# A change to a kernel

A Trainium2 kernel in raw Bass. Each change is traced through the code before it is run; then its result is given, and at the end why.

## The inputs

From the reference program:

~~~python
kernel_name = 'mk_sandwich_d1_jaxref_r8_e312d3'
~~~

The reference program's inputs, by name, type and shape:

~~~text
L0_attn_x: float32 [16, 256, 128]
L0_attn_W_qkv: float32 [128, 384]
L0_attn_b_qkv: float32 [384]
L0_attn_W_out: float32 [128, 128]
L0_attn_b_out: float32 [128]
L0_ffn_Wfc_s: float32 [128, 512]
L0_ffn_bfc_s: float32 [512]
L0_ffn_Wproj_s: float32 [512, 128]
L0_ffn_bproj_s: float32 [128]
L0_ffn_Wr: float32 [128, 8]
L0_ffn_Wfc: float32 [8, 128, 512]
L0_ffn_bfc: float32 [8, 512]
L0_ffn_Wproj: float32 [8, 512, 128]
L0_ffn_bproj: float32 [8, 128]
~~~

## The kernel

This version passes the check below. Parts that the changes do not touch are left out, as marked.

~~~python
from contextlib import ExitStack
import concourse.bass as bass
from concourse import mybir
F32 = mybir.dt.float32
F32R = mybir.dt.float32r
BF16 = mybir.dt.bfloat16
I32 = mybir.dt.int32
U32 = mybir.dt.uint32
ALU = mybir.AluOpType
ACT = mybir.ActivationFunctionType
AX = mybir.AxisListType
D = 128
L = 256
NB = 16
N = NB * L
NBLK = N // 128
NS = NB // 2
NE = 8
HC = 4
TS = 256
ES = N + TS
NT = (2 * N + NE * (TS - 1)) // TS
XR = 130
EW = 512 + 4 + 128 + 512
PADBITS = 1.0
NFT = 4
FSTEP = {3: 0, 5: 1, 7: 2, 9: 3, 11: 4, 13: 5, 14: 6, 15: 7}
# ... lines 28 to 30 left out
W_QKV, W_OUT, W_R, W_1, W_B1, W_2, W_B2 = 0, 384, 512, 520, 1032, 1036, 1548
W_N = W_B2 + 128
# ... lines 33 to 35 left out
    def need(self, kind, i, per=1):
        v = (i + 1) * per
        if i >= 0 and self.seen.get(kind, 0) < v:
            self.e.wait_ge(self.sems[kind], v)
            self.seen[kind] = v
    def done(self, ins, kind, by=1):
        ins.then_inc(self.sems[kind], by)
# ... lines 43 to 46 left out
def build(nc, ctx, x, cst, tok, wpk, brow, epk, out):
    def sb(name, shape, dt=F32):
        return ctx.enter_context(nc.sbuf_tensor(name, shape, dt))
# ... lines 50 to 58 left out
    WP = sb("WP", [128, W_N])
    EP = sb("EP", [128, NE * EW])
# ... lines 61 to 73 left out
    RS = [sb(f"RS{i}", [128, 2]) for i in range(2)]
    NM = [sb(f"NM{i}", [128, 2]) for i in range(2)]
# ... lines 76 to 101 left out
    XS = [sb(f"XS{i}", [128, 4, 2, XR]) for i in range(3)]
    XA = sb("XA", [128, NB, 256])
# ... lines 104 to 106 left out
    LG = [sb(f"LG{i}", [128, 4, 8]) for i in range(2)]
# ... lines 108 to 125 left out
    TCM = sb("TCM", [128, NT, 8])
    TCW = sb("TCW", [128, NT, 8])
    TE = sb("TE", [128, NT])
    TSU = sb("TSU", [128, NT])
    TJ = sb("TJ", [128, NT])
    TR = sb("TR", [128, NT])
    TP_ = sb("TP_", [128, 8])
    TRI = sb("TRI", [128, NT], I32)
    TWI = sb("TWI", [128, NT], I32)
    TPI = sb("TPI", [128, 8], I32)
# ... lines 136 to 142 stand in the diff
    YG += [t[:, :, :, :].rearrange("p b c d -> p (b c d)")[:, 0:1024] for t in XS[0:2]]
    YG = [t.rearrange("p (b c d) -> p b c d", b=4, c=2) for t in YG]
    ST4 = [sb(f"ST4{i}", [128, 4, 6]) for i in range(2)]
    MV4 = [sb(f"MV4{i}", [128, 4, 2]) for i in range(2)]
    VE4 = [sb(f"VE4{i}", [128, 4]) for i in range(2)]
# ... lines 148 to 151 left out
    P = [ctx.enter_context(nc.psum_tensor(f"P{i}", [128, 512], F32)) for i in range(8)]
# ... lines 153 to 161 left out
    sem("st1", "ag1", "ve1", "r1", "nm1", "xn", "xt", "xT", "qk", "vp", "rl", "E", "V", "F", "KV")
    sem("kc", "cu", "s0", "qt", "qT", "sbm", "in", "dm", "dr", "de", "rc", "pm", "nr", "n1", "a")
    sem("at", "aT", "o", "sq", "ve2", "r2", "x1", "st3", "ag3", "ve3", "r3", "nm3", "xs", "x2t", "hi", "lg")
    sem("f1", "g", "f2", "sh")
    sem("lgc", "mx", "mi", "dg", "ge", "g1a", "g1", "g2", "if", "mk", "ms", "mc", "rk", "rb", "pd", "sl", "si", "aux", "sc0", "sc1", "sc2")
    sem("ne", "t1", "t2", "tc", "tle", "tcc", "tcm", "tcw", "te", "tsu", "tj", "tr", "tl", "dpad")
    sem(*[f"xg{i}" for i in range(NX)], "w1h", "w1l", "bt", "bxt", "bhi", "blo", "b1", "bg", "b2", "yb", "ys")
# ... lines 169 to 178 left out
    with nc.Block() as block:
        @block.sync
        def _(e):
# ... lines 182 to 188 left out
            for i in range(NE):
                e.dma_start(EP[:, i * EW:(i + 1) * EW], epk[:, i, :]).then_inc(sems[f"dep{i}"], 16)
# ... lines 191 to 194 left out
            for i in range(NE):
                r = e.value_load(TPI[0:1, i:i + 1], min_val=0, max_val=NE * ES - TS)
                e.dma_start(xd[bass.ds(r, TS), :].rearrange("(j p) c -> p j c", p=128), PAD[:, :, :])\
# ... lines 198 to 201 left out
            for t in range(NT):
# ... lines 203 to 208 left out
                e.dma_start(XG[k][:, :, :], xd[bass.ds(r, TS), :].rearrange("(j p) c -> p j c", p=128))\
                    .then_inc(sems[f"xg{k}"], 16)
            for i in range(3):
                q.need(f"sy{i}", (NT - 1 - i) // 3, 32)
# ... lines 213 to 220 left out
        def _(e):
            q = Eng(e, sems)
            e.dma_start(BR[:, :], brow).then_inc(sems["dbr"], 16)
            e.dma_start(WP[:, 0:512], wpk[:, 0:512]).then_inc(sems["dwp"], 16)
            e.dma_start(WP[:, 512:W_N], wpk[:, 512:W_N]).then_inc(sems["dwf"], 16)
            e.dma_start(TOK[:, :], tok).then_inc(sems["dtok"], 16)
            def xn(i):
                q.need("nm1", i)
                q.need("xt", i - 2)
                for j in range(2):
                    m = e.activation(XN[i % 2][:, j, :], X[:, 2 * i + j, :], ACT.Identity,
                                     bias=NM[i % 2][:, j:j + 1], scale=RS[i % 2][:, j:j + 1])
                q.done(m, "xn")
            def xT(i):
                q.need("xt", i)
# ... lines 236 to 249 stand in the diff
                q.done(e.activation(V[i % 2][:, :, :], P[2][:, 0:256].rearrange("p (j n) -> p j n", j=2), ACT.Copy),
                       "V")
            def qT(i):
                q.need("qt", i)
                q.need("in", i - 1)
                q.done(e.activation(QT[:, :], P[0][:, 0:128], ACT.Copy), "qT")
            def aT(i):
                q.need("at", i)
                q.need("o", i - 2)
                q.done(e.activation(AT[i % 2][:, :, :], P[0][:, 0:256].rearrange("p (j t) -> p j t", j=2), ACT.Copy),
                       "aT")
            def sq(i):
                q.need("o", i)
                q.need("ve2", i - 2)
                for j in range(2):
                    if i or j:
                        q.need("sq", 2 * i + j - 1)
                    q.done(e.activation(SQ[:, :], P[6][:, j * 128:(j + 1) * 128], ACT.Square,
                                        accum_out=SS[i % 2][:, j:j + 1]), "sq")
            def xs(i):
                s = i // 2
                q.need("nm3", i)
                if s >= 3:
                    q.need(f"sc{s % 3}", s // 3 - 1, 128)
                for j in range(2):
                    m = e.activation(XS[s % 3][:, (2 * i + j) % 4, :, 0:128],
                                     X[:, 2 * i + j, :].unsqueeze(1).broadcast_to([128, 2, 128]), ACT.Identity,
                                     bias=NM3[i % 2][:, j:j + 1], scale=R3[i % 2][:, j:j + 1])
# ... lines 278 to 284 stand in the diff
                q.done(e.activation(GE[s % 2][:, :], DG[s % 2][:, :], ACT.Exp), "ge")
            def gelu(i, half, bank):
                q.need("f2", i - 2)
                for c in (2 * half, 2 * half + 1):
                    q.need("f1", 4 * i + c | 1)
                    q.done(e.activation(H[i % 2][:, c, :], P[bank][:, (c % 2) * 256:(c % 2) * 256 + 256],
                                        ACT.Gelu_apprx_tanh, bias=WP[:, W_B1 + c:W_B1 + c + 1]), "g")
            def sh(i, bank):
                q.need("f2", i)
                q.done(e.activation(SH[:, 2 * i:2 * i + 2, :], P[bank][:, 0:256].rearrange("p (j n) -> p j n", j=2),
                                    ACT.Copy), "sh")
            def rtile_hi(t):
# ... lines 297 to 300 left out
                q.done(e.activation(XH[t % 3][:, :], P[5 * (t % 2)][:, 0:256], ACT.Copy), "bhi")
            def rtile_gelu(t):
                q.need("b2", t - 2)
                if t < 2:
                    q.need("f2", NB - NFT - 1)
                q.need("bt", t)
                for c in range(HC):
# ... lines 308 to 314 stand in the diff
                    q.need(f"sy{t % 3}", t // 3 - 1, 32)
                for j in range(2):
# ... lines 317 to 344 stand in the diff
                sh(i, 2)
            rtile_hi(0)
            rtile_hi(1)
            rtile_gelu(0)
            for t in range(NT):
                if t + 2 < NT:
                    rtile_hi(t + 2)
                if t + 1 < NT:
                    rtile_gelu(t + 1)
                rtile_ys(t)
            def zn(g):
                q.need("nm4", g)
                q.need("ou", g - 2)
                for j in range(4):
                    m = e.activation(ZN[g % 2][:, j, :], SH[:, 4 * g + j, :], ACT.Identity,
                                     bias=NM4[g % 2][:, j:j + 1], scale=R4[g % 2][:, j:j + 1])
                q.done(m, "zn")
            gelu(NB - NFT, 0, 1)
            gelu(NB - NFT, 1, 2)
            g = 0
            for i in range(NB - NFT, NB):
                if i + 1 < NB:
                    b = 1 + 2 * ((i + 1 - NB + NFT) % 2)
                    gelu(i + 1, 0, b)
                    gelu(i + 1, 1, b + 1)
                sh(i, 6 + (i % 2))
# ... lines 371 to 376 left out
        def _(e):
# ... lines 378 to 384 left out
            def setup():
# ... lines 386 to 392 left out
                cw(e.tensor_scalar(WP[:, W_QKV:W_QKV + 128], WP[:, W_QKV:W_QKV + 128], s, None, ALU.mult), False)
                cw(e.tensor_scalar(BR[:, 0:128], BR[:, 0:128], s, None, ALU.mult))
                cw(e.tensor_scalar(BR[:, 0:256], BR[:, 0:256], 1e-4, None, ALU.add))
                cw(e.tensor_reduce(WM[:, 0:1], WP[:, W_OUT:W_OUT + 128], AX.X, ALU.add))
                cw(e.tensor_scalar(WM[:, 1:2], WM[:, 0:1], 1.0 / 128, None, ALU.mult))
                cw(e.tensor_scalar(WP[:, W_OUT:W_OUT + 128], WP[:, W_OUT:W_OUT + 128], WM[:, 1:2], None,
                                   ALU.subtract), False)
                cw(e.tensor_reduce(BM[:, 0:1], BR[:, 384:512], AX.X, ALU.add))
# ... lines 401 to 404 left out
                cw(e.scalar_tensor_tensor(BRR[:, :], BR[:, :], CS[0:2, C_UW:C_UW + 1], BT[:, :], ALU.mult, ALU.add),
# ... lines 406 to 411 left out
            def st1(i):
                q.need(f"dx{XOF[i]}", 0, 16)
                for j in range(2):
                    m = e.bn_stats(ST[i % 2][:, j, :], X[:, 2 * i + j, :])
                q.done(m, "st1")
            def ag1(i):
                q.need("st1", i)
                q.need("nm1", i - 2)
                for j in range(2):
                    m = e.bn_aggr(MV[i % 2][:, j, :], ST[i % 2][:, j, :])
                q.done(m, "ag1")
            def ve1(i):
                q.need("ag1", i)
                q.need("r1", i - 2)
                q.done(e.tensor_scalar(VE[i % 2][:, :], MV[i % 2][:, :, 1], 1e-5, None, ALU.add), "ve1")
            def nm1(i):
                q.need("r1", i)
                q.need("xn", i - 2)
                q.done(e.scalar_tensor_tensor(NM[i % 2][:, :], MV[i % 2][:, :, 0], -1.0, RS[i % 2][:, :],
                                              ALU.mult, ALU.mult), "nm1")
            def feat(i):
                q.need("E", i)
                if i >= 3:
                    q.need("KV", 2 * (i - 3) + 1)
                    q.need("qt", i - 3)
                    q.need("s0", i - 3)
                    q.need("pm", 4 * (i - 3) + 3)
                q.done(e.scalar_tensor_tensor(F[i % 3][:, :, :], P[1][:, :].rearrange("p (j n) -> p j n", j=2), 1e-4,
                                              EX[i % 2][:, :, :], ALU.max, ALU.add), "F")
            def dm(i):
                q.need("kc", i)
                q.need("dr", i - 1)
                q.done(e.tensor_tensor(DT[:, :, :], P[5][:, 0:256].rearrange("p (j n) -> p j n", j=2),
                                       F[i % 3][:, :, 0:128], ALU.mult), "dm")
            def dr(i):
                q.need("dm", i)
                q.need("rc", i - 2)
                q.done(e.tensor_reduce(DN[i % 2][:, :, :], DT[:, :, :].rearrange("p j (h e) -> p j h e", e=8), AX.X,
                                       ALU.add), "dr")
            def de(i):
                q.need("dr", i)
                q.done(e.tensor_scalar(DN[i % 2][:, :, :], DN[i % 2][:, :, :], 1e-6, None, ALU.add), "de")
            def rc(i):
                q.need("de", i)
                q.need("a", i - 2)
                q.done(e.reciprocal(RD[i % 2][:, :, :], DN[i % 2][:, :, :]), "rc")
            def sbm(i):
                q.need("s0", i)
                q.need("in", i - 1)
                q.done(e.tensor_tensor(SBM[:, :], P[5][:, 256:384], BMASK, ALU.mult), "sbm")
            def pm(u):
                i, j, hf = u // 4, (u // 2) % 2, u % 2
                q.need("cu", u)
                qv = F[i % 3][:, j, 64 * hf:64 * hf + 64].rearrange("p (h e) -> p h e", e=8)
                q.need("nr", 2 * i + j - 2)
                q.done(e.tensor_tensor(PR[j][:, 512 * hf:512 * hf + 512].rearrange("p (h f e) -> p h f e", f=8, e=8),
                                       P[3 + u % 2][:, :].rearrange("p (h f e) -> p h f e", f=8, e=8),
                                       qv.unsqueeze(2).broadcast_to([128, 8, 8, 8]), ALU.mult), "pm")
            def nr(b):
                i, j = b // 2, b % 2
                q.need("pm", 2 * b + 1)
                q.need("a", i - 2)
                q.done(e.tensor_reduce(NU[i % 2][:, j, :], PR[j][:, :].rearrange("p (a e) -> p a e", e=8), AX.X,
                                       ALU.add), "nr")
            def n1(i):
                q.need("nr", 2 * i + 1)
                q.need("in", i)
                q.done(e.tensor_tensor(NU[i % 2][:, 1, :], NU[i % 2][:, 1, :], P[5][:, 0:128], ALU.add), "n1")
            def aa(i):
                q.need("n1", i)
                q.need("rc", i)
                q.need("at", i - 2)
# ... lines 484 to 487 left out
            def ve2(i):
                q.need("sq", 2 * i + 1)
                q.need("r2", i - 2)
                q.done(e.tensor_scalar(VE2[i % 2][:, :], SS[i % 2][:, :], 1.0 / 128, 1e-5, ALU.mult, ALU.add), "ve2")
            def x1(i):
                q.need("r2", i)
                q.need("xn", i)
                for j in range(2):
                    m = e.scalar_tensor_tensor(X[:, 2 * i + j, :], P[6][:, 128 * j:128 * j + 128],
                                               R2[i % 2][:, j:j + 1], X[:, 2 * i + j, :], ALU.mult, ALU.add)
                q.done(m, "x1")
            def st3(i):
                q.need("x1", i)
# ... lines 501 to 503 left out
            def ag3(i):
                q.need("st3", i)
                q.need("nm3", i - 2)
# ... lines 507 to 509 left out
            def ve3(i):
                q.need("ag3", i)
                q.need("r3", i - 2)
                q.done(e.tensor_scalar(VE3[i % 2][:, :], MV3[i % 2][:, :, 1], 1e-5, None, ALU.add), "ve3")
            def nm3(i):
                q.need("r3", i)
                q.need("xs", i - 2)
                q.done(e.scalar_tensor_tensor(NM3[i % 2][:, :], MV3[i % 2][:, :, 0], -1.0, R3[i % 2][:, :],
                                              ALU.mult, ALU.mult), "nm3")
            def lgc(i):
                s = i // 2
# ... lines 521 to 527 stand in the diff
                lg = LG[k]
                q.need("dg", s - 2)
                q.need("if", s - 2)
                for b in range(4):
                    m = e.max(MX[k][:, b, :], lg[:, b, :])
# ... lines 533 to 535 left out
                for b in range(4):
                    m = e.max_index(MI[k][:, b, :], MX[k][:, b, :], lg[:, b, :])
# ... lines 538 to 542 left out
                q.need("rk", s - 2)
# ... lines 544 to 552 left out
                q.done(e.tensor_reduce(MS[:, :], MK[k][:, :, :, :].rearrange("p b c e -> p e (b c)"), AX.X, ALU.add),
                       "ms")
                q.need("ms", s)
                q.need("rk", s - 1)
                q.done(e.tensor_tensor(MC[k][:, :], MC[1 - k][:, :], MS[:, :], ALU.add), "mc")
            def route_b(s):
                k = s % 2
                g = XS[s % 3]
# ... lines 561 to 565 left out
                q.need("rk", s)
                q.need("pd", s - 2)
                q.done(e.tensor_tensor(RB[k][:, :, :], P[5][:, 0:32].rearrange("p (b e) -> p b e", e=8),
                                       CS[:, C_BASE:C_BASE + 8].unsqueeze(1).broadcast_to([128, 4, 8]), ALU.add),
                       "rb")
                q.need("rb", s)
# ... lines 572 to 576 left out
                q.done(e.tensor_reduce(SL[k][:, :, :], PD[k][:, :, :, :], AX.X, ALU.add), "sl")
                q.need("sl", s)
                q.done(e.tensor_copy(SI[s % 3][:, :, :], SL[k][:, :, :]), "si")
            def route_g(s):
                k = s % 2
                g = XS[s % 3]
                q.need("ge", s)
                q.need("g1", s - 2)
                q.done(e.tensor_scalar(G1[k][:, :], GE[k][:, :], 1.0, None, ALU.add), "g1a")
                q.need("g1a", s)
                q.done(e.reciprocal(g[:, :, 0, 129:130].rearrange("p b o -> p (b o)"), G1[k][:, :]), "g1")
                q.need("g1", s)
                q.done(e.tensor_tensor(g[:, :, 1, 129:130].rearrange("p b o -> p (b o)"), GE[k][:, :],
                                       g[:, :, 0, 129:130].rearrange("p b o -> p (b o)"), ALU.mult), "g2")
            def tiles():
                for i in range(NE):
                    q.need(f"dep{i}", 0, 16)
                b2 = EP[:, :].rearrange("p (e w) -> p e w", w=EW)[:, :, 516:644]
                cw(e.tensor_tensor(b2, b2, WP[:, W_B2:W_B2 + 128].unsqueeze(1).broadcast_to([128, NE, 128]), ALU.add))
                q.need("ne", 0)
                ne = P[5][:, 0:8]
                q.done(e.tensor_scalar(TI1[:, :], ne, float(TS - 1), None, ALU.add), "t1")
                q.done(e.tensor_tensor(TP_[:, :], ne, CS[:, C_BASE:C_BASE + 8], ALU.add), "tr")
                q.need("t1", 0)
                q.done(e.tensor_scalar(TI2[:, :], TI1[:, :], 8, None, ALU.logical_shift_right), "t2")
                q.need("tr", 0)
# ... lines 603 to 610 left out
                q.done(e.tensor_reduce(TCC[:, :], TLE[:, :, :], AX.X, ALU.add), "tcc")
                q.need("tcc", 0)
                tio = CS[:, C_TI:C_TI + NT]
                q.done(e.tensor_tensor(TCM[:, :, :], TCC[:, :].unsqueeze(1).broadcast_to([128, NT, 8]),
                                       tio.unsqueeze(2).broadcast_to([128, NT, 8]), ALU.is_le), "tcm")
                q.need("tcm", 0)
                q.done(e.tensor_tensor(TCW[:, :, :], TCM[:, :, :], tcb.broadcast_to([128, NT, 8]), ALU.mult), "tcw")
                q.done(e.tensor_reduce(TE[:, :], TCM[:, :, :], AX.X, ALU.add), "te")
                q.need("tcw", 0)
                q.done(e.tensor_reduce(TSU[:, :], TCW[:, :, :], AX.X, ALU.add), "tsu")
# ... lines 621 to 626 left out
                q.done(e.scalar_tensor_tensor(TR[:, :], TE[:, :], float(ES), TJ[:, :], ALU.mult, ALU.add), "tr")
                q.need("tr", 1)
                q.done(e.tensor_scalar(TRI[:, :], TR[:, :], float(NE * ES), None, ALU.min), "tl")
                q.done(e.tensor_scalar(TWI[:, :], TE[:, :], float(NE - 1), float(EW), ALU.min, ALU.mult), "tl")
                q.need("tl", 2)
            def rt_weights(t):
                r = e.value_load(TWI[0:1, t:t + 1], min_val=0, max_val=(NE - 1) * EW)
# ... lines 634 to 647 stand in the diff
                    q.need("b1", 4 * (t - 3) + 3)
                q.done(e.tensor_tensor(XL[t % 3][:, :], P[5 * (t % 2)][:, 0:256],
                                       XH[t % 3][:, :].bitcast(F32), ALU.subtract), "blo")
            def rt_yb(t):
                q.need("b2", t)
# ... lines 653 to 659 stand in the diff
                q.need("sh", 2 * g + 1)
                q.done(e.tensor_tensor(SH[:, 4 * g:4 * g + 4, :], SH[:, 4 * g:4 * g + 4, :], YG[g][:, :, 0, :],
                                       ALU.add), "z1")
            def z2(g):
                q.need("z1", g)
                q.done(e.tensor_tensor(SH[:, 4 * g:4 * g + 4, :], SH[:, 4 * g:4 * g + 4, :], YG[g][:, :, 1, :],
                                       ALU.add), "z2")
# ... lines 667 to 677 left out
            def ve4(g):
                q.need("ag4", g)
                q.need("r4", g - 2)
                q.done(e.tensor_scalar(VE4[g % 2][:, :], MV4[g % 2][:, :, 1], 1e-5, None, ALU.add), "ve4")
            def nm4(g):
                q.need("r4", g)
# ... lines 684 to 751 stand in the diff
            rt_lo(0)
            rt_lo(1)
# ... lines 754 to 762 stand in the diff
                    ag4(g - 1)
                z2(g)
                if g >= 1:
                    ve4(g - 1)
# ... lines 767 to 773 left out
        def _(e):
# ... lines 775 to 780 left out
            def r1(i):
                q.need("xn", i - 2)
                pw(RS[i % 2][:, :], VE[i % 2][:, :], "r1", i, ("ve1", i))
            def r2(i):
                q.need("x1", i - 2)
                pw(R2[i % 2][:, :], VE2[i % 2][:, :], "r2", i, ("ve2", i))
            def r3(i):
                q.need("xs", i - 2)
                pw(R3[i % 2][:, :], VE3[i % 2][:, :], "r3", i, ("ve3", i))
# ... lines 790 to 802 left out
            def scat(s, half):
                q.need("si", s)
                q.need("aux", s)
                q.need("g2", s)
                q.need("xs", 2 * s + 1)
                for b in (2 * half, 2 * half + 1):
                    for c in range(2):
                        e.indirect_dma_start(xd[:, :], bass.IndirectOffsetOnAxis(ap=SI[s % 3][:, b, c:c + 1], axis=0),
                                             XS[s % 3][:, b, c, :], None).then_inc(sems[f"sc{s % 3}"], 16)
            def rt_sc(t):
                q.need("ys", t)
                for j in range(2):
                    e.indirect_dma_start(yd[:, :], bass.IndirectOffsetOnAxis(
                        ap=XG[t % NX][:, j, 128:129].bitcast(I32), axis=0), YS[t % 3][:, j, :], None,
                        bounds_check=2 * N - 1, oob_is_err=False).then_inc(sems[f"sy{t % 3}"], 16)
            def fin_o(g):
                q.need("zn", g)
                if g >= 3:
                    q.need(f"do{g % 3}", g // 3 - 1, 16)
# ... lines 822 to 841 stand in the diff
                r4(g)
                if g >= 1:
                    fin_o(g - 1)
            fin_o(NS - 1)
        @block.tensor
        def _(e):
            q = Eng(e, sems)
            def tr(dst, src, **kw):
# ... lines 850 to 863 stand in the diff
                for j in range(2):
                    d = P[1][:, 256 * j:256 * j + 256]
# ... lines 866 to 873 stand in the diff
                    m = mm(d, XT[i % 2][:, j, :], WP[:, W_QKV + 256:W_QKV + 384], False, True)
                q.done(m, "vp")
            def kc(i):
                q.need("F", i)
                f = F[i % 3]
                mm(P[5][:, 0:128], TRIM, f[:, 0, 128:256])
                mm(P[5][:, 128:256], ONEM, f[:, 0, 128:256], True, False)
                q.done(mm(P[5][:, 128:256], TRIM, f[:, 1, 128:256], False, True), "kc")
            def cu(u):
                b, hf = u // 2, u % 2
                q.need("KV", b)
                q.need("pm", u - 2)
                kvv = KV[b % 4][:, :, :, :].rearrange("p h f e -> p (h f e)")
                q.done(mm(P[3 + u % 2][:, :], TRIM, kvv[:, 512 * hf:512 * hf + 512]), "cu")
            def s0(i):
                q.need("V", i)
                q.need("F", i)
                q.need("n1", i - 1)
# ... lines 892 to 916 stand in the diff
                    m = mm(d, AT[i % 2][:, j, :], WP[:, W_OUT:W_OUT + 128], False, True)
# ... lines 918 to 943 stand in the diff
                mm(R, STB[:, :], m[:, :, 0, :], True, False)
                mm(R, STB[:, :], m[:, :, 1, :], False, False)
                for d in range(1, 4):
                    for c in range(2):
                        mm(R[:, 8 * d:32], ONB[:, :], m[:, 0:4 - d, c, :], False, False)
                q.done(mm(R, ONB[:, :], MC[1 - k][:, :].unsqueeze(1).broadcast_to([128, 4, 8]), False, True), "rk")
            def f1(i, half, bank):
                q.need("hi", i)
                for c in (2 * half, 2 * half + 1):
                    q.done(mm(P[bank][:, 256 * (c % 2):256 * (c % 2) + 256], WP[:, W_1 + 128 * c:W_1 + 128 * c + 128],
                              XA[:, i, :]), "f1")
            def f2(i, bank):
                for j in range(2):
                    d = P[bank][:, 128 * j:128 * j + 128]
                    for c in range(HC):
                        q.need("g", 4 * i + c)
                        m = mm(d, H[i % 2][:, c, 128 * j:128 * j + 128], WP[:, W_2 + 128 * c:W_2 + 128 * c + 128],
                               c == 0, c == HC - 1)
                q.done(m, "f2")
            def ne():
                q.need("mc", NS - 1)
                q.need("rb", NS - 1)
                q.done(mm(P[5][:, 0:8], ONB[:, :], MC[(NS - 1) % 2][:, :]), "ne")
            def rt_xt(t):
# ... lines 968 to 970 left out
                for j in range(2):
                    m = tr(P[5 * (t % 2)][:, 128 * j:128 * j + 128], XG[t % NX][:, j, 0:128])
                q.done(m, "bxt")
            def rt_1(t):
# ... lines 975 to 977 left out
                for c in range(HC):
                    bk = 1 + 2 * (t % 2) + c // 2
                    if t >= 2:
                        q.need("bg", 4 * (t - 2) + c | 1)
                    d = P[bk][:, 256 * (c % 2):256 * (c % 2) + 256]
                    wh, wl = (W1T[t % 2][:, s, 128 * c:128 * c + 128] for s in range(2))
                    mm(d, wh, XH[t % 3][:, :], True, False)
                    mm(d, wh, XL[t % 3][:, :], False, False)
                    q.done(mm(d, wl, XH[t % 3][:, :], False, True), "b1")
            def rt_2(t):
                r = e.value_load(TWI[0:1, t:t + 1], min_val=0, max_val=(NE - 1) * EW)
                offs = [e.snap(r + 644 + 128 * c) for c in range(HC)]
                q.need("yb", t - 1)
                for c in range(HC):
                    q.need("bg", 4 * t + c)
                    for j in range(2):
                        m = mm(P[6 + j][:, 0:128], H[t % 2][:, c, 128 * j:128 * j + 128],
# ... lines 995 to 1036 stand in the diff
                if i == n0:
                    q.need("F", NB - 1)
                f1(i, 1, 1)
                q.need("sh", i - 1)
                f2(i, 2)
            ne()
            q.need("aT", NB - 1)
# ... lines 1044 to 1046 left out
            q.need("sh", n1 - 1)
            q.need("pm", 4 * NB - 1)
            q.need("g", 4 * n1 - 1)
            q.need("lgc", NB - 1)
            rt_1(0)
            for t in range(NT):
                if t + 2 < NT:
                    rt_xt(t + 2)
                if t + 1 < NT:
                    rt_1(t + 1)
                rt_2(t)
            q.need("bg", 4 * NT - 1)
            f1(n1, 0, 1)
            f1(n1, 1, 2)
            q.need("yb", NT - 1)
            for i in range(n1, NB):
                if i + 1 < NB:
                    b = 1 + 2 * ((i + 1 - n1) % 2)
                    if i > n1:
                        q.need("g", 4 * (i - 1) + 3)
                    f1(i + 1, 0, b)
                    f1(i + 1, 1, b + 1)
                if i >= n1 + 2:
                    q.need("sh", i - 2)
                f2(i, 6 + (i % 2))
def kernel(L0_attn_x, L0_attn_W_qkv, L0_attn_b_qkv, L0_attn_W_out, L0_attn_b_out, L0_ffn_Wfc_s, L0_ffn_bfc_s,
# ... lines 1073 to 1086 left out
    cst[:, C_TI:C_TI + NT] = np.arange(NT)
# ... lines 1088 to 1113 left out
~~~

## The check

Each version is built for the chip and then run in the instruction-level simulator with its race detector on. The run must end, and the outputs must be finite and agree with the reference within bounds. A version can fail by a data race, a semaphore race, a deadlock, NaN or inf, wrong values, a read of memory that it has not written, or a refusal by the build. The simulator fills memory that was never written with NaN and refuses most reads of bytes that still belong to an earlier tile.

## Change 1, to the kernel above

~~~diff
--- before.py
+++ after.py
@@ -136,7 +136,7 @@
     NX = 8
     XG = [sb(f"XG{i}", [128, 2, XR]) for i in range(NX)]
     W1T = [sb(f"W1T{i}", [128, 2, 512], F32R) for i in range(2)]
-    BT12 = [sb(f"BT12{i}", [128, 132]) for i in range(2)]
+    BT12 = [sb(f"BT12{i}", [128, 132]) for i in range(3)]
     YB = NU
     YS = AT + XN[0:1]
     YG = [t[:, :, :, :].rearrange("p h f e -> p (h f e)") for t in KV] + [t[:, :] for t in PR]
@@ -236,14 +236,16 @@
                 q.need("vp", i - 2)
                 q.done(e.activation(XT[i % 2][:, :, :], P[0][:, 0:256].rearrange("p (j t) -> p j t", j=2), ACT.Copy),
                        "xT")
-            def EV(i):
+            def relu(i):
                 q.need("qk", i)
                 q.need("E", i - 1)
                 q.done(e.activation(RL[:, :, :], P[1][:, :].rearrange("p (j n) -> p j n", j=2), ACT.Relu,
                                     bias=WM[:, 2:3], scale=-1.0), "rl")
+            def exp(i):
                 q.need("rl", i)
                 q.need("F", i - 2)
                 q.done(e.activation(EX[i % 2][:, :, :], RL[:, :, :], ACT.Exp, scale=-1.0), "E")
+            def vcopy(i):
                 q.need("vp", i)
                 q.need("KV", 2 * (i - 2) + 1)
                 q.need("s0", i - 2)
@@ -278,7 +280,7 @@
                 q.done(m, "xs")
             def hi(i):
                 q.need("x2t", i)
-                q.done(e.activation(XA[:, i, :], P[6][:, 0:256], ACT.Copy), "hi")
+                q.done(e.activation(XA[:, i, :], P[7][:, 0:256], ACT.Copy), "hi")
             def ge(s):
                 q.need("dg", s)
                 q.need("g2", s - 2)
@@ -308,7 +310,7 @@
                     q.need("b1", 4 * t + c | 1)
                     bk = 1 + 2 * (t % 2) + c // 2
                     q.done(e.activation(H[t % 2][:, c, :], P[bk][:, (c % 2) * 256:(c % 2) * 256 + 256],
-                                        ACT.Gelu_apprx_tanh, bias=BT12[t % 2][:, c:c + 1]), "bg")
+                                        ACT.Gelu_apprx_tanh, bias=BT12[t % 3][:, c:c + 1]), "bg")
             def rtile_ys(t):
                 q.need("yb", t)
                 if t >= 3:
@@ -317,28 +319,31 @@
                     m = e.activation(YS[t % 3][:, j, :], YB[t % 2][:, j, :], ACT.Copy,
                                      scale=XG[t % NX][:, j, 129:130])
                 q.done(m, "ys")
-            for k in range(-2, NB + 2):
+            for k in range(-2, NB + 3):
                 if k - 1 in FSTEP:
                     sh(FSTEP[k - 1], 2)
-                if 0 <= k + 1 < NB:
-                    xn(k + 1)
+                if 0 <= k - 2 < NB:
+                    xs(k - 2)
+                    hi(k - 2)
                 if 0 <= k < NB:
                     qT(k)
                 if 0 <= k + 1 < NB:
-                    xT(k + 1)
+                    relu(k + 1)
                 if 0 <= k - 1 < NB:
-                    xs(k - 1)
-                    hi(k - 1)
+                    aT(k - 1)
                 if 0 <= k + 1 < NB:
-                    EV(k + 1)
-                if k >= 3 and k % 2 == 1:
-                    ge((k - 3) // 2)
+                    exp(k + 1)
+                    vcopy(k + 1)
+                if k >= 4 and k % 2 == 0:
+                    ge((k - 4) // 2)
+                if 0 <= k - 1 < NB:
+                    sq(k - 1)
+                if 0 <= k + 2 < NB:
+                    xn(k + 2)
+                    xT(k + 2)
                 if k in FSTEP:
                     gelu(FSTEP[k], 0, 7)
-                    gelu(FSTEP[k], 1, 7)
-                if 0 <= k < NB:
-                    aT(k)
-                    sq(k)
+                    gelu(FSTEP[k], 1, 6)
             for i in range(len(FSTEP), NB - NFT):
                 gelu(i, 0, 7)
                 gelu(i, 1, 1)
@@ -521,7 +526,7 @@
                 q.need("lg", i)
                 q.need("mi", s - 2)
                 q.done(e.tensor_copy(LG[s % 2][:, 2 * (i % 2):2 * (i % 2) + 2, :],
-                                     P[6][:, 256:272].rearrange("p (b e) -> p b e", e=8)), "lgc")
+                                     P[7][:, 256:272].rearrange("p (b e) -> p b e", e=8)), "lgc")
             def route_a(s):
                 q.need("lgc", 2 * s + 1)
                 k = s % 2
@@ -634,14 +639,15 @@
                 k = t % 2
                 if t >= 2:
                     q.need("b1", 4 * (t - 2) + 3)
-                    q.need("bg", 4 * (t - 2) + 3)
                     q.need("w1l", t - 2)
-                    q.need("yb", t - 2)
+                if t >= 3:
+                    q.need("bg", 4 * (t - 3) + 3)
+                    q.need("yb", t - 3)
                 q.done(e.tensor_copy(W1T[k][:, 0, :], EP[:, bass.ds(r, 512)]), "w1h")
                 q.need("w1h", t)
                 q.done(e.tensor_tensor(W1T[k][:, 1, :], EP[:, bass.ds(r, 512)], W1T[k][:, 0, :].bitcast(F32),
                                        ALU.subtract), "w1l")
-                q.done(e.tensor_copy(BT12[k][:, :], EP[:, bass.ds(r + 512, 132)]), "bt")
+                q.done(e.tensor_copy(BT12[t % 3][:, :], EP[:, bass.ds(r + 512, 132)]), "bt")
             def rt_lo(t):
                 q.need("bhi", t)
                 if t >= 3:
@@ -653,7 +659,7 @@
                 q.need("ys", t - 2)
                 bk = 6
                 for j in range(2):
-                    m = e.tensor_tensor(YB[t % 2][:, j, :], P[bk + j][:, 0:128], BT12[t % 2][:, 4:132], ALU.add)
+                    m = e.tensor_tensor(YB[t % 2][:, j, :], P[bk + j][:, 0:128], BT12[t % 3][:, 4:132], ALU.add)
                 q.done(m, "yb")
             def z1(g):
                 q.need(f"yg{g}", 0, 16)
@@ -684,68 +690,73 @@
                 q.need("zn", g - 2)
                 q.done(e.scalar_tensor_tensor(NM4[g % 2][:, :], MV4[g % 2][:, :, 0], -1.0, R4[g % 2][:, :],
                                               ALU.mult, ALU.mult), "nm4")
-            st1(0)
-            st1(1)
-            ag1(0)
-            ag1(1)
-            ve1(0)
-            ve1(1)
+            def first(i):
+                st1(i)
+                ag1(i)
+                ve1(i)
+            first(0)
+            first(1)
             nm1(0)
+            nm1(1)
             setup()
-            for k in range(-1, NB + 2):
-                a_, b_, n_ = 0 <= k < NB, 0 <= k - 1 < NB, 0 <= k + 1 < NB
+            first(2)
+            for k in range(-1, NB + 3):
+                a_, b_, c_ = 0 <= k < NB, 0 <= k - 1 < NB, 0 <= k - 2 < NB
+                n_, m_ = 0 <= k + 1 < NB, 0 <= k + 3 < NB and k >= 0
+                if a_:
+                    dm(k)
+                if m_:
+                    st1(k + 3)
+                if a_:
+                    dr(k)
+                if m_:
+                    ag1(k + 3)
+                if a_:
+                    de(k)
+                if m_:
+                    ve1(k + 3)
+                if a_:
+                    rc(k)
+                    sbm(k)
+                if c_:
+                    nm3(k - 2)
+                if a_:
+                    pm(4 * k)
+                    if k + 2 < NB:
+                        nm1(k + 2)
+                    pm(4 * k + 1)
+                if n_:
+                    feat(k + 1)
+                if c_:
+                    lgc(k - 2)
+                if a_:
+                    pm(4 * k + 2)
+                if k >= 4 and k % 2 == 0:
+                    route_b((k - 4) // 2)
+                if a_:
+                    nr(2 * k)
+                if b_:
+                    ve2(k - 1)
+                if a_:
+                    pm(4 * k + 3)
                 if b_:
                     x1(k - 1)
-                if n_ and k >= 0:
-                    nm1(k + 1)
-                if a_:
-                    dm(k)
+                if a_:
+                    nr(2 * k + 1)
                 if b_:
                     st3(k - 1)
-                if a_:
-                    dr(k)
+                if k >= 3 and k % 2 == 1:
+                    route_a((k - 3) // 2)
                 if b_:
                     ag3(k - 1)
                 if a_:
-                    de(k)
+                    n1(k)
                 if b_:
                     ve3(k - 1)
                 if a_:
-                    rc(k)
-                    sbm(k)
-                    pm(4 * k)
-                    pm(4 * k + 1)
-                if b_:
-                    nm3(k - 1)
-                if a_:
-                    pm(4 * k + 2)
-                if k >= 3 and k % 2 == 1:
-                    route_b((k - 3) // 2)
-                if a_:
-                    pm(4 * k + 3)
-                    nr(2 * k)
-                if n_:
-                    feat(k + 1)
-                if b_:
-                    lgc(k - 1)
-                if k >= 2 and k % 2 == 0:
-                    route_a(k // 2 - 1)
-                if a_:
-                    nr(2 * k + 1)
-                if 0 <= k + 2 < NB and k >= 0:
-                    st1(k + 2)
-                if a_:
-                    n1(k)
-                if 0 <= k + 2 < NB and k >= 0:
-                    ag1(k + 2)
-                if a_:
                     aa(k)
-                if k >= 3 and k % 2 == 1:
-                    route_g((k - 3) // 2)
-                if 0 <= k + 2 < NB and k >= 0:
-                    ve1(k + 2)
-                if a_:
-                    ve2(k)
+                if k >= 4 and k % 2 == 0:
+                    route_g((k - 4) // 2)
             tiles()
             rt_weights(0)
             rt_weights(1)
@@ -754,9 +765,8 @@
             for t in range(NT):
                 if t + 2 < NT:
                     rt_lo(t + 2)
+                    rt_weights(t + 2)
                 rt_yb(t)
-                if t + 2 < NT:
-                    rt_weights(t + 2)
             for g in range(NS):
                 z1(g)
                 if g >= 1:
@@ -822,20 +832,20 @@
                 q.done(e.tensor_tensor(OU[g % 3][:, :, :], ZN[g % 2][:, :, :], X[:, 4 * g:4 * g + 4, :], ALU.add),
                        "ou")
             q.done(e.memset(MH[:, :], -0.5), "mh")
-            r1(0)
-            r1(1)
-            for k in range(-1, NB + 3):
+            for i in range(3):
+                r1(i)
+            for k in range(-1, NB + 5):
+                if k >= 5:
+                    scat((k - 5) // 2, (k - 5) % 2)
+                if 0 <= k + 3 < NB and k >= 0:
+                    r1(k + 3)
                 if 0 <= k - 1 < NB:
-                    r3(k - 1)
+                    r2(k - 1)
                 if 0 <= k + 1 < NB:
                     kv(2 * k + 2)
                     kv(2 * k + 3)
-                if 0 <= k + 2 < NB and k >= 0:
-                    r1(k + 2)
-                if 0 <= k < NB:
-                    r2(k)
-                if k >= 3:
-                    scat((k - 3) // 2, (k - 3) % 2)
+                if 0 <= k - 1 < NB:
+                    r3(k - 1)
             for t in range(NT):
                 rt_sc(t)
             for g in range(NS):
@@ -850,14 +860,17 @@
                 return e.matmul(dst, src, ID, start=True, stop=True, is_transpose=True)
             def mm(dst, lhsT, rhs, start=True, stop=True):
                 return e.matmul(dst, lhsT, rhs, start=start, stop=stop)
+            def nf(k):
+                return sum(1 for j in FSTEP if j < k)
             def proj_t(i):
                 q.need("dcst", 0, 16)
                 q.need("xn", i)
-                q.need("qT", i - 1)
+                q.need("aT", i - 3)
+                q.need("xT", i - 1)
                 for j in range(2):
                     m = tr(P[0][:, 128 * j:128 * j + 128], XN[i % 2][:, j, :])
                 q.done(m, "xt")
-            def proj(i):
+            def proj_qk(i):
                 q.need("cw", 13)
                 q.need("xT", i)
                 q.need("F", i - 1)
@@ -866,8 +879,9 @@
                     mm(d, ONE2[:, :], BRR[:, 0:256], True, False)
                     m = mm(d, XT[i % 2][:, j, :], WP[:, W_QKV:W_QKV + 256], False, True)
                 q.done(m, "qk")
+            def proj_v(i):
                 q.need("V", i - 1)
-                q.need("sh", sum(1 for k in FSTEP if k < i - 1) - 1)
+                q.need("sh", nf(i - 1) - 1)
                 for j in range(2):
                     d = P[2][:, 128 * j:128 * j + 128]
                     mm(d, ONE2[:, :], BRR[:, 256:384], True, False)
@@ -892,25 +906,26 @@
                 q.done(mm(P[5][:, 256:384], F[i % 3][:, 0, 128:256], V[i % 2][:, 0, :]), "s0")
             def qt(i):
                 q.need("F", i)
-                q.need("aT", i - 1)
+                q.need("xT", min(i + 1, NB - 1))
                 q.done(tr(P[0][:, 0:128], F[i % 3][:, 1, 0:128]), "qt")
             def inter(i):
                 q.need("qT", i)
                 q.need("sbm", i)
                 q.need("dm", i)
-                if i >= 3 and i % 2 == 1:
-                    q.need("rb", (i - 3) // 2)
+                if i >= 4 and i % 2 == 0:
+                    q.need("rb", (i - 4) // 2)
                 q.done(mm(P[5][:, 0:128], QT[:, :], SBM[:, :]), "in")
             def at(i):
                 q.need("a", i)
-                q.need("xT", min(i + 1, NB - 1))
-                q.need("qT", i)
+                q.need("qT", min(i + 1, NB - 1))
                 for j in range(2):
                     m = tr(P[0][:, 128 * j:128 * j + 128], A[i % 2][:, j, :])
                 q.done(m, "at")
             def o(i):
                 q.need("aT", i)
-                q.need("lgc", i - 1)
+                q.need("x1", i - 1)
+                q.need("sq", 2 * i - 1)
+                q.need("g", 4 * nf(i + 1) - 1)
                 for j in range(2):
                     d = P[6][:, 128 * j:128 * j + 128]
                     mm(d, ONE2[:, :], BRR[:, 384:512], True, False)
@@ -918,26 +933,26 @@
                 q.done(m, "o")
             def x2t(i):
                 q.need("xs", i)
-                q.need("sq", 2 * i + 1)
-                q.need("x1", i)
+                q.need("lgc", i - 1)
+                q.need("g", 4 * nf(i + 2) - 1)
                 s = i // 2
                 for j in range(2):
-                    m = tr(P[6][:, 128 * j:128 * j + 128], XS[s % 3][:, (2 * i + j) % 4, 0, 0:128])
+                    m = tr(P[7][:, 128 * j:128 * j + 128], XS[s % 3][:, (2 * i + j) % 4, 0, 0:128])
                 q.done(m, "x2t")
             def lg(i):
                 q.need("dwf", 0, 16)
                 q.need("hi", i)
                 for j in range(2):
-                    m = mm(P[6][:, 256 + 8 * j:264 + 8 * j], XA[:, i, 128 * j:128 * j + 128], WP[:, W_R:W_R + 8])
+                    m = mm(P[7][:, 256 + 8 * j:264 + 8 * j], XA[:, i, 128 * j:128 * j + 128], WP[:, W_R:W_R + 8])
                 q.done(m, "lg")
             def rk(s):
                 k = s % 2
                 q.need("mk", s)
                 q.need("mc", s - 1)
-                i = min(2 * s + 3, NB - 1)
+                i = min(2 * s + 4, NB - 1)
                 q.need("dm", i)
                 q.need("sbm", i)
-                if i < 2 * s + 3:
+                if i < 2 * s + 4:
                     q.need("n1", i)
                 R = P[5][:, 0:32]
                 m = MK[k]
@@ -995,42 +1010,51 @@
                                EP[:, bass.ds(offs[c], 128)], c == 0, c == HC - 1)
                 q.done(m, "b2")
             proj_t(0)
-            proj(0)
-            for k in range(0, NB + 2):
-                a_, b_, n_ = 0 <= k < NB, 0 <= k - 1 < NB, 0 <= k + 1 < NB
+            proj_qk(0)
+            proj_v(0)
+            proj_t(1)
+            for k in range(0, NB + 3):
+                a_, b_, c_, n_ = 0 <= k < NB, 0 <= k - 1 < NB, 0 <= k - 2 < NB, 0 <= k + 1 < NB
                 if a_:
                     s0(k)
                     kc(k)
                     cu(4 * k)
+                if n_:
+                    proj_qk(k + 1)
+                if a_:
+                    qt(k)
+                if c_:
+                    x2t(k - 2)
+                if a_:
                     cu(4 * k + 1)
-                    qt(k)
+                if c_:
+                    lg(k - 2)
+                if b_:
+                    at(k - 1)
                 if n_:
-                    proj_t(k + 1)
-                if k >= 3 and k % 2 == 1:
-                    rk((k - 3) // 2)
+                    proj_v(k + 1)
                 if a_:
                     cu(4 * k + 2)
+                if k >= 4 and k % 2 == 0:
+                    rk((k - 4) // 2)
+                if b_:
+                    o(k - 1)
+                if a_:
                     cu(4 * k + 3)
                     inter(k)
                 if k in FSTEP:
+                    q.need("lgc", min(k - 2, NB - 1))
                     f1(FSTEP[k], 0, 7)
-                if b_:
-                    x2t(k - 1)
-                if n_:
-                    proj(k + 1)
-                if b_:
-                    lg(k - 1)
+                if 0 <= k + 2 < NB:
+                    proj_t(k + 2)
                 if k in FSTEP:
-                    q.need("g", 4 * FSTEP[k] + 1)
-                    f1(FSTEP[k], 1, 7)
-                if a_:
-                    at(k)
-                    o(k)
-                if k in FSTEP:
+                    q.need("x1", min(k - 1, NB - 1))
+                    f1(FSTEP[k], 1, 6)
                     q.need("V", min(k + 1, NB - 1))
                     q.need("sh", FSTEP[k] - 1)
                     f2(FSTEP[k], 2)
             n0, n1 = len(FSTEP), NB - NFT
+            q.need("lgc", NB - 1)
             for i in range(n0, n1):
                 q.need("g", 4 * (i - 1) + 3)
                 f1(i, 0, 7)
~~~

### Trace

1. Hunks in order.
- H1: `BT12` gets 3 slots; Scalar `rtile_gelu`, Vector `rt_weights` and `rt_yb` index it `t % 3`.
- H2: Scalar `EV` splits into `relu`, `exp`, `vcopy`.
- H3: `hi`, `lgc`, `x2t`, `lg` move from `P[6]` to `P[7]`; the second `gelu`/`f1` half moves from `P[7]` to `P[6]`.
- H4: Scalar, Vector, GpSimd and Tensor loops are re-skewed.
- H5: `rt_weights` waits on `bg`/`yb` at t-3; it now precedes `rt_yb(t)`.
- H6: new PE waits for `P[0]`, `P[2]`, `P[5]`, `P[6]`, `P[7]`.

2. Increment order. Each semaphore counts calls, so each function must run in rising index. Scalar: `xn`/`xT(k+2)` from k=-2, `relu(k+1)`, `aT(k-1)` to k=16, `xs(k-2)` to k=17, `ge` 0..7 at k=4..18. Vector: `nm1` 0, 1, then k+2 for k=0..13; `st1` 0, 1, 2, then 3..15; `route_a` k=3..17, `route_b` k=4..18. GpSimd `scat` k=5..20 gives s=0..7. All indices are covered once.

3. Prologue, `MV`/`ST`/`VE` with two slots. `first(2)` runs `st1(2)` into `ST[0]`, last read by `ag1(0)`; `ve1(0)` waited on `ag1` 0 earlier on this queue. `ag1(2)` has `q.need("nm1", i - 2)`, and `nm1(0)` precedes it. `ag1(2)` also overwrites `MV[0]` read by `ve1(0)`: `nm1(0)` waited `r1` 0, which waited `ve1` 0. In the loop, `ag1(k+3)` needs `nm1(k+1)`, issued in trip k-1. `r1(2)` needs `xn` 0 and `ve1` 2; `ve1(2)` follows `setup()`, which needs nothing printed from GpSimd. `nm1(k+2)` reads `MV[k%2]`, next written by `ag1(k+4)`, which waits for it. Closed.

4. `P[0]`. PE order in trip k: `qt(k)`, `at(k-1)`, `proj_t(k+2)`. `qt(k)` needs `xT` k+1, the reader of the previous write; `at(k-1)` needs `qT` k; `proj_t(k+2)` needs `aT` k-1 and `xT` k+1. At k=0, `at` is absent and `proj_t(2)` must follow `qT(0)`: `inter(0)` stands before it with `q.need("qT", i)`. At k=15, `qt(15)` follows `at(13)` of trip 14 (no `proj_t(16)`); its reader `aT(13)` is covered by `o(13)` waiting `aT` 13. At k=16, `at(15)` follows `at(14)`; `o(14)` waited `aT` 14. Every write has its reader behind it.

5. `P[7]`. Trip k: `x2t(k-2)`, `hi`, `lg`, `lgc`, then `f1(.,0,7)`. `x2t(i)` needs `g` 4·nf(i+2)-1: for i=2, nf(4)=1, `g` index 3, the last gelu of FFN 0. `lg` needs `hi`; `f1` half 0 needs `lgc` k-2. `gelu` waits on `4*i+c|1`, both matmuls of the bank. The tail loop gets `q.need("lgc", NB - 1)`, and `g` 4(i-1)+3. Closed.

6. `P[6]`. `o(i)` in trip i+1 needs `x1` i-1, `sq` 2i-1, `g` 4·nf(i+1)-1; for i=3, nf(4)=1, index 3, the half-1 gelu of trip 3. `f1(.,1,6)` needs `x1` k-1, which follows `r2`, `ve2`, `sq` 2(k-1)+1. So `sq` (Scalar) and `x1` (Vector) never overlap either. After the loop, `rt_2` writes `P[6+j]`: PE waited `lgc` 15, issued in Vector trip 17 after `x1(15)` of trip 16; `o` waited only `x1` 14, but `xs` 15 in `x2t(15)` follows `nm3`, `st3`, `x1(15)`. Ordered by that chain.

7. `P[2]`. `proj_v(i)` runs in trip i-1 and needs `sh` nf(i-1)-1: for i=5, nf(4)=1, `sh` 0, following `f2(0)` of trip 3. Scalar issues `sh` first in trip 4. `f2` needs `V` k+1. For k=15, `V` 15 and `sh` 6. Matches.

8. `P[5]`. Trip k: `s0`, `kc`, `rk` (even k), `inter`. `s0(k)` needs `n1` k-1. `rk(s)` at k=2s+4 needs `dm`, `sbm` of k; `inter(k)` needs `rb`. Could `dm(k)` read while `s0` writes? `kc` is after `s0` on PE and the Trainium skill page "PSUM — Partial Sum Buffer" states matmuls complete in program order. s=6: 2s+4=16, i=15, waits `n1` 15. s=7 at k=18: `rk(7)` overwrites `P[5][:, 0:32]`, read by `route_b(6)`'s `rb`. It waits `mk` 7 from `route_a(7)` in Vector trip 17, and `mc` 6. `rb(6)` ran in trip 16 followed by `q.need("rb", s)` on Vector itself, before `route_a(7)`. Closed by the `mk` 7 wait, since `rb(6)` comes before `route_a(7)` on Vector.

9. Deadlock, trip k=4, one cycle at a time. PE `proj_qk(5)` needs `xT` 5 (Scalar end of trip 3, before gelu) and `F` 4. `xn(5)` needs `nm1` 5, Vector trip 3 after `pm(12)`. PE `x2t(2)` needs `xs` 2, needing `nm3(2)`, which precedes `pm` in Vector trip 4 and needs `r3(2)` (GpSimd end of trip 3, after `ve3(2)`). `cu(17)` needs `pm` 15. Vector `feat(5)` needs `E` 5: Scalar `exp(5)` follows `aT(3)`, needing PE `at(3)`, which follows `cu(17)`, `lg(2)` and needs `a` 3, `qT` 4; none depends on `feat(5)`. `cu(18)` needs `pm` 16. `route_b(0)` needs `rk(0)`, placed after `cu(18)` and `proj_v(5)`. `ge(0)` needs `dg` 0 from trip 3. `ve2(3)` needs `sq(3)`, needing `o(3)`, before `cu(19)`. GpSimd `r2(3)` follows `r1(7)`, needing `xn` 5 and `ve1(7)`, both earlier. `pm(19)` needs `cu(19)`, needing `pm` 17. `kv(10)` follows `r2(3)`; its body is left out. `vcopy(5)` needs `KV` 7, from GpSimd trip 2.

10. FFN trips. PE `f1` half 1 needs `x1(k-1)`, and `proj_t(k+2)` precedes it, so Scalar `xT(k+2)` completes before `gelu`. `f2` needs `g`, both on that Scalar trip. `gelu` needs `f2` i-2. No cycle.

11. `XS` and scatter. `xs(6)` (s=3, trip 8) needs `sc0` 128, from `scat(0,·)` at GpSimd k=5, 6, each needing `g2` 0 (Vector trip 4) and `xs` 1. `scat(s,0)` heads GpSimd trip 2s+5 and needs only trip 2s+4 work. The `aux` increment in `route_b` is left out. `X`: `x1(i)` needs `xn` i; `xs(i)` follows `x1`.

12. Routed phase. `rt_weights(t+2)` writes `W1T[t%2]` after `b1` 4t+3 and `BT12[(t+2)%3]` after `bg` 4(t-1)+3 and `yb` t-1, the readers of that slot. For t=0 slot 2 is fresh. PE `rt_1(t)` was issued in trip t-1, so the wait precedes `rt_yb(t)` without a cycle; `rt_1(t+2)` comes after `rt_2(t)`. `rt_yb(t)` reads `BT12` after `b2` t, which follows `bg` and so `bt` t. `rt_lo(t+2)` needs `bhi` t+2, Scalar issuing it before `rtile_gelu(t+1)`. Growth is 528 bytes per partition; the total cannot be formed.

13. Two-slot Scalar buffers. `XT[i%2]`: `xT(i)` needs `vp` i-2; `proj_qk(i-2)` precedes it. `XN`: `xn` needs `xt` i-2. `P[1]`: `proj_qk` needs `F` i-1; `feat` follows `E`, hence `relu`. `RL`: `relu` needs `E` i-1. `QT`/`SBM`: need `in` i-1. `DT`, `NU`, `RD` keep their waits. `YS`, `YB` aliases come after the main loop as before.

14. Weighing. No unordered access and no wait cycle was found in the printed lines. The riskiest new access is `o(i)` writing `P[6]` after the half-1 gelu, closed by `q.need("g", 4 * nf(i + 1) - 1)`; next is `rk(7)`, closed by its wait on `mk` 7. The remaining risk lies in left-out bodies (`kv`, `route_a`, `aa`). The forecast is a pass.

Verdict before the run: it passes the check (chance of passing: 66 in 100).

### Result

The version passed the check.

## Why change 1 passed

A near version deadlocked:

~~~text
DeadlockException: Deadlock detected!
simulate(): machine quiescent with 21 timeline(s) still parked — deadlock:
  core 0 I-2146: parked on SemWait { wait: SyncWait { sync_type: semaphore, id: 125, ant_name: Some("s_nm1"), wait_mode: sem_ge_imm, wait_value: Some(1), wait_reg: None }, receive_overhead_ns: 7 }
  core 0 I-4956: parked on SemWait { wait: SyncWait { sync_type: semaphore, id: 126, ant_name: Some("s_xn"), wait_mode: sem_ge_imm, wait_value: Some(1), wait_reg: None }, receive_overhead_ns: 8 }
[cut]
~~~

From that version to this one:

~~~diff
--- before.py
+++ after.py
@@ -697,8 +697,8 @@
             first(0)
             first(1)
-            first(2)
             nm1(0)
             nm1(1)
             setup()
+            first(2)
             for k in range(-1, NB + 3):
                 a_, b_, c_ = 0 <= k < NB, 0 <= k - 1 < NB, 0 <= k - 2 < NB
~~~

The re-skewed Vector prologue computes three blocks of statistics over two-slot buffers, and the third call is the tight spot. `ag1` holds `q.need("nm1", i - 2)`. For i=2 this becomes `wait_ge` on `nm1` with value (0+1)·1 = 1. The only instruction that increments `nm1` is the Vector function `nm1`, on the same queue.

The rule comes from the code of `need` and `done`: a wait on a semaphore that only this queue increments must be issued after the incrementing instruction. The Trainium skill page "PSUM — Partial Sum Buffer" states that the VectorE queue is strict FIFO. The passing version places `first(2)` after `nm1(0)`, `nm1(1)` and `setup()`, so the count reaches 1.

The near version issued `first(2)` before `nm1(0)`, so `ag1(2)` waited on an increment queued behind it. The message shows I-2146 parked on `s_nm1` with wait_value 1. It does not name the engine: this is likely `ag1(2)`, or Scalar `xn(0)`, whose `q.need("nm1", i)` has the same value. I-4956, parked on `s_xn` at 1, is likely PE `proj_t(0)` or GpSimd `r1(2)`, both waiting for `xn(0)`. In the kernel before the change, the prologue aggregated only blocks 0 and 1, whose `nm1` indices -2 and -1 emit no wait. Behaviour on a chip: not run.

The trace in hindsight. Step 3 decided it: it quoted `q.need("nm1", i - 2)` for `ag1(2)` and noted that `nm1(0)` precedes it. Two statements are slightly off, and neither touches the result. Step 1 counts the `P[2]` waits as new, but `nf(i - 1) - 1` equals the old sum and the `V` and `sh` waits keep their values. Step 3 places `nm1(k+1)` in trip k-1, but for k=0 `nm1(1)` is issued in the prologue. Several closures rested on left-out lines or a guess: step 3 on the `setup()` body and the waits hidden there, step 8 on the `mk` increment inside `route_a`, step 9 on the `kv` body, step 11 on the `aux` increment in `route_b`, step 6 on the left-out increments in `st3` and `ag3`. The pass settles these for the simulator's run: no cycle, no detected race, and the third `BT12` slot of 528 bytes per partition fits.

To carry over. When a prologue is deepened in raw Bass, list every `need` in the newly early calls whose semaphore the same queue increments, and confirm with real indices that the incrementing call is issued before it.
